# Re-timing of the first value projection, the expert-key load and the expert-key norm stages within the attention plan

A Trainium2 kernel in raw Bass, reviewed for correctness before it was run.

## The reference

~~~python
import numpy as np
import jax
import jax.numpy as jnp
def _softmax(x, axis=-1):
    return jax.nn.softmax(x, axis=axis)
def _gelu(x):
    return jax.nn.gelu(x, approximate=True)
def _silu(x):
    return jax.nn.silu(x)
def _sigmoid(x):
    return jax.nn.sigmoid(x)
def _layernorm(x, axis=-1, eps=1e-05):
    m = jnp.mean(x, axis=axis, keepdims=True)
    v = jnp.var(x, axis=axis, keepdims=True)
    return (x - m) / jnp.sqrt(v + eps)
def _scatter_add(tgt, idx, src, axis=0):
    return tgt.at[idx].add(src)
def _segment_sum(src, seg, n):
    return jax.ops.segment_sum(src, seg, n)
kernel_name = 'mk_seq_postln_d1_jaxref_r8_bb4353'
def setup_inputs(seed: int=0):
    np.random.seed(seed)
    _w = jnp.asarray
    def _L0_attn_setup():
        import jax, jax.numpy as jnp
        import numpy as np
        HEADS = 16
        KV_HEADS = 4
        DIM_HEAD = 128
        DIM = 256
        ROPE_BASE = 10000.0
        def rotate_half(t):
            t1, t2 = jnp.split(t, 2, axis=-1)
            return jnp.concatenate((-t2, t1), axis=-1)
        def apply_rotary(t, cos, sin):
            return t * cos + rotate_half(t) * sin
        key = jax.random.key(seed)
        ks = jax.random.split(key, 6)
        b, n = (4, 128)
        s = 1.0 / np.sqrt(DIM)
        x = jax.random.normal(ks[0], (b, n, DIM), dtype=jnp.float32)
        Wq = jax.random.normal(ks[1], (DIM, HEADS * DIM_HEAD), dtype=jnp.float32) * s
        Wk = jax.random.normal(ks[2], (DIM, KV_HEADS * DIM_HEAD), dtype=jnp.float32) * s
        Wv = jax.random.normal(ks[3], (DIM, KV_HEADS * DIM_HEAD), dtype=jnp.float32) * s
        Wo = jax.random.normal(ks[4], (HEADS * DIM_HEAD, DIM), dtype=jnp.float32) * s
        head_scale = 1.0 + 0.02 * jax.random.normal(ks[5], (1, HEADS, 1, 1), dtype=jnp.float32)
        return {'x': x, 'Wq': Wq, 'Wk': Wk, 'Wv': Wv, 'Wo': Wo, 'head_scale': head_scale}
    _L0_attn_in = _L0_attn_setup()
    def _L0_ffn_setup():
        import jax, jax.numpy as jnp
        import numpy as np
        LN_EPS = 1e-05
        L2_EPS = 1e-12
        def _l2norm(v, axis):
            n = jnp.sqrt(jnp.sum(v * v, axis=axis, keepdims=True))
            return v / jnp.maximum(n, L2_EPS)
        key = jax.random.key(seed)
        ks = jax.random.split(key, 4)
        B, N, D, E, S, H = (8, 256, 256, 16, 128, 64)
        x = jax.random.normal(ks[0], (B, N, D), dtype=jnp.float32)
        mu = jax.random.normal(ks[1], (D, E, S), dtype=jnp.float32) / np.sqrt(D)
        W1 = jax.random.normal(ks[2], (E, D, H), dtype=jnp.float32) * np.sqrt(2.0 / D)
        W2 = jax.random.normal(ks[3], (E, H, D), dtype=jnp.float32) * np.sqrt(2.0 / (H + D))
        return {'x': x, 'gamma': jnp.ones((D,), jnp.float32), 'beta': jnp.zeros((D,), jnp.float32), 'mu': mu, 'scale': jnp.ones((1,), jnp.float32), 'W1': W1, 'b1': jnp.zeros((E, H), jnp.float32), 'W2': W2, 'b2': jnp.zeros((E, D), jnp.float32)}
    _L0_ffn_in = _L0_ffn_setup()
    _d = {'L0_attn_x': _L0_attn_in['x'], 'L0_attn_Wq': _L0_attn_in['Wq'], 'L0_attn_Wk': _L0_attn_in['Wk'], 'L0_attn_Wv': _L0_attn_in['Wv'], 'L0_attn_Wo': _L0_attn_in['Wo'], 'L0_attn_head_scale': _L0_attn_in['head_scale'], 'L0_ffn_gamma': _L0_ffn_in['gamma'], 'L0_ffn_beta': _L0_ffn_in['beta'], 'L0_ffn_mu': _L0_ffn_in['mu'], 'L0_ffn_scale': _L0_ffn_in['scale'], 'L0_ffn_W1': _L0_ffn_in['W1'], 'L0_ffn_b1': _L0_ffn_in['b1'], 'L0_ffn_W2': _L0_ffn_in['W2'], 'L0_ffn_b2': _L0_ffn_in['b2']}
    _x0 = _d['L0_attn_x']
    _d['L0_attn_x'] = jax.random.normal(jax.random.fold_in(jax.random.key(seed), 1), (2, 1024, 256), dtype=_x0.dtype)
    del _x0
    return _d
def reference(L0_attn_x, L0_attn_Wq, L0_attn_Wk, L0_attn_Wv, L0_attn_Wo, L0_attn_head_scale, L0_ffn_gamma, L0_ffn_beta, L0_ffn_mu, L0_ffn_scale, L0_ffn_W1, L0_ffn_b1, L0_ffn_W2, L0_ffn_b2):
    def _L0_attn_ref(x, Wq, Wk, Wv, Wo, head_scale):
        import jax, jax.numpy as jnp
        import numpy as np
        HEADS = 16
        KV_HEADS = 4
        DIM_HEAD = 128
        DIM = 256
        ROPE_BASE = 10000.0
        def rotate_half(t):
            t1, t2 = jnp.split(t, 2, axis=-1)
            return jnp.concatenate((-t2, t1), axis=-1)
        def apply_rotary(t, cos, sin):
            return t * cos + rotate_half(t) * sin
        b, n, _ = x.shape
        q = (x @ Wq).reshape(b, n, HEADS, DIM_HEAD).transpose(0, 2, 1, 3)
        k = (x @ Wk).reshape(b, n, KV_HEADS, DIM_HEAD).transpose(0, 2, 1, 3)
        v = (x @ Wv).reshape(b, n, KV_HEADS, DIM_HEAD).transpose(0, 2, 1, 3)
        inv_freq = 1.0 / ROPE_BASE ** (jnp.arange(0, DIM_HEAD, 2, dtype=jnp.float32) / DIM_HEAD)
        freqs = jnp.arange(n, dtype=jnp.float32)[:, None] * inv_freq[None, :]
        emb = jnp.concatenate((freqs, freqs), axis=-1)
        cos, sin = (jnp.cos(emb), jnp.sin(emb))
        q = apply_rotary(q, cos, sin)
        k = apply_rotary(k, cos, sin)
        rep = HEADS // KV_HEADS
        k = jnp.repeat(k, rep, axis=1)
        v = jnp.repeat(v, rep, axis=1)
        scale = 1.0 / jnp.sqrt(jnp.array(DIM_HEAD, dtype=x.dtype))
        scores = jnp.einsum('bhid,bhjd->bhij', q, k) * scale
        causal = jnp.tril(jnp.ones((n, n), dtype=bool))
        scores = jnp.where(causal, scores, jnp.finfo(scores.dtype).min)
        attn = jax.nn.softmax(scores, axis=-1)
        out = jnp.einsum('bhij,bhjd->bhid', attn, v)
        out = out * head_scale
        out = out.transpose(0, 2, 1, 3).reshape(b, n, HEADS * DIM_HEAD)
        return out @ Wo
    def _L0_ffn_ref(x, gamma, beta, mu, scale, W1, b1, W2, b2):
        import jax, jax.numpy as jnp
        import numpy as np
        LN_EPS = 1e-05
        L2_EPS = 1e-12
        def _l2norm(v, axis):
            n = jnp.sqrt(jnp.sum(v * v, axis=axis, keepdims=True))
            return v / jnp.maximum(n, L2_EPS)
        B, N, D = x.shape
        _, E, S = mu.shape
        mean = jnp.mean(x, axis=-1, keepdims=True)
        var = jnp.mean(jnp.square(x - mean), axis=-1, keepdims=True)
        x_ln = (x - mean) / jnp.sqrt(var + LN_EPS) * gamma + beta
        x_n = _l2norm(x_ln, -1) * scale
        mu_n = _l2norm(mu, 0)
        logits = jnp.einsum('bnd,des->bnes', x_n, mu_n)
        dispatch = jax.nn.softmax(logits, axis=1)
        combine = jax.nn.softmax(logits.reshape(B, N, E * S), axis=-1)
        slot_in = jnp.einsum('bnd,bnes->besd', x_ln, dispatch)
        h = jax.nn.gelu(jnp.einsum('besd,edh->besh', slot_in, W1) + b1[None, :, None, :], approximate=False)
        slot_out = jnp.einsum('besh,ehd->besd', h, W2) + b2[None, :, None, :]
        out = jnp.einsum('bsd,bns->bnd', slot_out.reshape(B, E * S, D), combine)
        return out
    x = L0_attn_x
    x = _layernorm(x + _L0_attn_ref(x, L0_attn_Wq, L0_attn_Wk, L0_attn_Wv, L0_attn_Wo, L0_attn_head_scale), axis=-1)
    x = _layernorm(x + _L0_ffn_ref(x, L0_ffn_gamma, L0_ffn_beta, L0_ffn_mu, L0_ffn_scale, L0_ffn_W1, L0_ffn_b1, L0_ffn_W2, L0_ffn_b2), axis=-1)
    return x
_drawn_inputs = setup_inputs
def setup_inputs(seed=0):
    import zlib
    import numpy as np
    out = dict(_drawn_inputs(seed))
    spreads = {'L0_ffn_gamma': (1.0, 0.6),
     'L0_ffn_beta': (0.0, 0.711),
     'L0_ffn_b1': (0.0, 0.8),
     'L0_ffn_b2': (0.0, 0.318)}
    factors = {'L0_attn_head_scale': 8.0, 'L0_ffn_mu': 8.0, 'L0_ffn_W1': 3.228, 'L0_ffn_W2': 2.916}
    for name, (base, spread) in spreads.items():
        noise = np.random.default_rng([zlib.crc32(name.encode()), seed]).standard_normal(out[name].shape)
        drawn = base * np.exp(spread * noise) if base else spread * noise
        out[name] = jnp.asarray(drawn.astype(out[name].dtype))
    for name, factor in factors.items():
        out[name] = (out[name] * factor).astype(out[name].dtype)
    return out
~~~

## The kernel before

This version passed the check below.

Parts that the change does not touch are left out, as marked.

~~~python
from collections import Counter
from contextlib import ExitStack
import concourse.bass as bass
import numpy as np
from concourse import mybir
F32 = mybir.dt.float32
F32R = mybir.dt.float32r
BF16 = mybir.dt.bfloat16
ALU = mybir.AluOpType
ACT = mybir.ActivationFunctionType
AX_X = mybir.AxisListType.X
P = 128
BANK = 512
LN_EPS = 1e-5
L2_EPS = 1e-12
HIDDEN = -(2.0 ** 120)
PARTS = ((0, 0), (0, 1), (1, 0))
def plan_attention(sequences, heads, groups):
    plan, deferred, later = [], [], []
    total, share = sequences * heads, heads // groups
    tiles = [(w, p) for w in range(4) for p in range(w + 1)]
    flow = [(H, w, p) for H in range(total) for w, p in tiles]
    def settle():
        plan.extend(deferred)
        deferred[:] = later
        later.clear()
    def weights(who, n):
        plan.append((f"load_q{n % 2}" if who == "q" else f"load_{who}", n))
        if who == "k":
            plan.append(("scale_k", n))
        plan.extend([("weights_hi", who, n), ("weights_lo", who, n)])
    def out_weights(H):
        plan.extend([(kind, H) for kind in ("load_o", "scale_out", "out_hi", "out_lo")])
    def rope(who, n):
        plan.append(("project", who, n))
        deferred.extend([(kind, who, n) for kind in ("take", "swap", "times_cos", "times_sin", "rope_add")])
    def split_rope(who, n):
        plan.extend([("rope_hi", who, n), ("rope_lo", who, n)])
    def top(H, i):
        plan.extend([("scores", H, i), ("max", H, i)])
        deferred.append(("exp", H, i))
    def weigh(H, w, p):
        plan.append(("weigh", H, w, p))
        if p == w:
            deferred.extend([("invert", H, w), ("mixed_hi", H, w), ("mixed_lo", H, w)])
    def output(H, *ws):
        plan.extend([("output", H, w) for w in ws])
        plan.extend([("add_output", H, w) for w in ws])
    def turn_x(b, c):
        plan.extend([("turn_x", b, c), ("xT_hi", b, c), ("xT_lo", b, c)])
    def values(m, half):
        plan.append(("project_v", m, half))
        plan.extend([(kind, G, half) for kind in ("v_hi", "v_lo") for G in (2 * m, 2 * m + 1)])
    weights("k", 0)
    weights("q", 0)
    plan.append(("load_tables",))
    weights("v", 0)
    weights("q", 1)
    turn_x(0, 0)
    turn_x(0, 1)
    def pieces(*places):
        for who, half in places:
            plan.extend([(kind, who, half) for kind in ("near", "far", "join", "part_hi", "part_lo")])
    plan.extend([("first", who, half) for half in range(2) for who in ("k", "q")])
    pieces(("k", 0), ("q", 0))
    pieces(("k", 1))
    for i in range(2):
        plan.extend([("scores", 0, i), ("max", 0, i), ("exp", 0, i)])
    pieces(("q", 1))
    values(0, 0)
    rope("q", 1)
    weights("q", 2)
    out_weights(0)
    settle()
    for i in range(2, 6):
        top(0, i)
        settle()
    def early(H, n):
        pairs, first = 4, heads
        calm = (3, 4, 5, 8, 9, 10, 11, 13)
        if H in calm:
            i = calm.index(H)
            if n == 0:
                plan.extend([("mu_squares", i), ("mu_fold", i)])
            if n == 9:
                plan.extend([("mu_sums", i), ("mu_taken", i)])
        if H == 14 and n == 0:
            plan.append(("mu_norms",))
        if H == 14 and n == 3:
            plan.append(("mu_inv",))
        r = H - first
        if r == 0 and 5 <= n < 9:
            plan.extend([("row_stats", 2 * (n - 5)), ("row_stats", 2 * (n - 5) + 1)])
        if r == 0 and n == 9:
            plan.extend([("row_vary",), ("row_std_1",)])
        if r == 1 and n == 2:
            plan.extend([("row_inv_1",), ("row_std_2",)])
        if r == 1 and n == 4:
            plan.append(("row_inv_2",))
        if 2 <= r < 2 + pairs:
            j = r - 2
            if n == 0:
                plan.append(("row_centre", j))
            if n == 2:
                plan.append(("row_gamma", j))
            if n == 5:
                plan.extend([("row_beta", j), ("row_normal", j)])
            if n == 9:
                plan.append(("row_squares", j))
        if r == 6 and n == 2:
            plan.append(("row_length",))
        if r == 6 and n == 4:
            plan.append(("row_scale",))
        if r in (8, 10, 11, 12):
            j = (8, 10, 11, 12).index(r)
            if n == 0:
                plan.append(("row_unit", j))
            if n == 9:
                plan.extend([("turn_unit", j), ("unit_hi", j), ("unit_lo", j)])
    for step, (H, w, p) in enumerate(flow):
        n = step % len(tiles)
        following, ahead = H + 1 < total, H + 2 < total
        G, place = H // share, H % share
        group_ahead = G + 1 < sequences * groups
        if n == (0 if H else 4) and group_ahead:
            if place == 0:
                weights("k", G + 1)
            if place == 2 and G % 2:
                weights("v", (G + 1) // 2)
        if n == 2 and H + 3 < total:
            weights("q", H + 3)
        if n == 4 and following:
            out_weights(H + 1)
        if H == 0 and n == 2 and sequences > 1:
            plan.append(("load_x", 1))
        plan.append(("turn_exps", H, w, p))
        plan.extend([("exps_hi", H, w, p), ("exps_lo", H, w, p)])
        if step >= 2:
            weigh(*flow[step - 2])
        if n != 1:
            settle()
        if n == 0:
            top(H, 6)
            if H == 0:
                values(0, 1)
        if n == 1:
            if H == 0:
                split_rope("q", 1)
            if ahead:
                rope("q", H + 2)
            settle()
        if n == 2 and H:
            output(H - 1, 2, 3)
        if n == 3:
            top(H, 7)
        if following:
            for i in {4: (2, 3), 5: (0, 1), 7: (4,), 8: (5,)}.get(n, ()):
                top(H + 1, i)
        if n == 6:
            output(H, 0, 1)
        if n == 9 and group_ahead:
            if place == 1:
                rope("k", G + 1)
            if place >= 2 and G % 2:
                values((G + 1) // 2, place - 2)
        if n == 7 and ahead:
            split_rope("q", H + 2)
        if n == 6 and group_ahead and place == 2:
            split_rope("k", G + 1)
        if H in (0, 12) and n == 9 and sequences > 1:
            turn_x(1, H // 12)
        early(H, n)
    weigh(*flow[-2])
    weigh(*flow[-1])
    settle()
    settle()
    output(total - 1, 2, 3)
    return plan
PENDING = []
def attention(*stage):
    PENDING.append(stage)
def attend(shared, gamma_d, beta_d, row_scale_d, nc, y_sb, slot_vectors, mu_loaded, mu_d, x_d, wq_d, wk_d, wv_d, wo_d, head_scale_d, cos_d, sin_d, ident_d, hidden_d):
    B, N, D = x_d.shape
    DH = P
    HEADS = wq_d.shape[1] // DH
    GROUPS = wk_d.shape[1] // DH
    SHARE = HEADS // GROUPS
    TILES = N // P
    KT = D // P
    SCALE = DH ** -0.5
    PAIR = 2 * P
    assert TILES == 8 and KT == 2 and B == 2 and HEADS == 16
    E, S = mu_d.shape[1:]
    plan = plan_attention(B, HEADS, GROUPS)
    kinds, at = {}, {}
    for item in plan:
        at[item] = kinds.get(item[0], 0)
        kinds[item[0]] = at[item] + 1
    def count(kind, *which):
        return at[(kind, *which)] + 1
    HELD = 2
    QUERIES = 2
    LINES = 3
    BANKS = {"turn_x": 2, "mu_sums": 1, "turn_unit": 1, "first": 1, "project": 2, "project_v": 2, "output": 1}
    def banks_of(item):
        return (2 if item[2] >= 4 else 1) if item[0] == "scores" else BANKS[item[0]]
    ring_at, ring_before, held, place = {}, {}, {}, 0
    for item in plan:
        if item[0] == "scores" or item[0] in BANKS:
            n = banks_of(item)
            place = (place + n - 1) // n * n % 4
            ring_at[item] = place
            ring_before[item] = list(dict.fromkeys(held[k] for k in range(place, place + n) if k in held))
            for k in range(place, place + n):
                held[k] = item
            place += n
    flow = [item[1:] for item in plan if item[0] == "turn_exps"]
    flow_at = {tile: n for n, tile in enumerate(flow)}
    windows = [item[1:] for item in plan if item[0] == "output"]
    window_at = {window: n for n, window in enumerate(windows)}
    takes = [item[1:] for item in plan if item[0] == "take"]
    ropes = [item[1:] for item in plan if item[0] == "rope_add"]
    with ExitStack() as ctx:
        def sb(name, shape, dt=F32):
            return ctx.enter_context(nc.sbuf_tensor(name, shape, dt))
        def psum(name, shape, dt=F32):
            return ctx.enter_context(nc.psum_tensor(name, shape, dt))
        def sem(name):
            return ctx.enter_context(nc.semaphore(name))
        xT = (shared["xT"], sb("xT_1", [P, 2, KT, N], F32R))
        rows, units, ident, gamma, beta = (
            shared[name] for name in ("rows", "units", "ident", "gamma", "beta"))
        norms, inv_mu, ffn_scale = (shared[name] for name in ("norms", "inv_mu", "scale"))
        qT = sb("qT", [P, QUERIES, 2, N], F32R)
        kT = sb("kT", [P, 2, 2, N], F32R)
        taken = sb("taken", [P, N])
        v_parts = sb("v_parts", [P, LINES, 2, N], F32R)
        exps = [sb(f"exps{w}", [P, 2, (w + 1) * PAIR]) for w in range(4)]
        exp_parts = sb("exp_parts", [P, HELD, 2, BANK], F32R)
        mixed = sb("mixed", [P, 2, 2, PAIR], F32R)
        cos_sb = sb("cos_sb", [P, N])
        sin_sb = sb("sin_sb", [P, N])
        rotated = sb("rotated", [P, N])
        cos_part = sb("cos_part", [P, 2, N])
        raw_kv = sb("raw_kv", [P, KT, PAIR])
        raw_q = sb("raw_q", [P, KT, DH])
        raw_o = sb("raw_o", [P, D])
        wkv_sb = sb("wkv_sb", [P, 2, KT, PAIR], F32R)
        wq_sb = sb("wq_sb", [P, 2, KT, DH], F32R)
        wo_sb = sb("wo_sb", [P, 2, 2, D], F32R)
        hidden = sb("hidden", [P, N])
        head_scale = sb("head_scale", [P, HEADS])
        unit = sb("unit", [P, 2])
        neg_max = sb("neg_max", [P, 2, TILES])
        row_sum = sb("row_sum", [P, 2, TILES])
        inv_sum = sb("inv_sum", [P, 2, TILES])
        bn = sb("bn", [P, 2, 6])
        mean_var = sb("mean_var", [P, TILES, 2])
        row_std = sb("row_std", [P, TILES])
        row_inv_1 = sb("row_inv_1", [P, TILES])
        row_inv_2 = sb("row_inv_2", [P, TILES])
        row_inv_12 = sb("row_inv_12", [P, TILES])
        row_off_1 = sb("row_off_1", [P, TILES])
        row_off_12 = sb("row_off_12", [P, TILES])
        row_sq = sb("row_sq", [P, TILES])
        row_factor = sb("row_factor", [P, TILES])
        ring = psum("ring", [P, 4 * BANK])
        turned = psum("turned", [P, 2, BANK])
        mix = psum("mix", [P, 2, BANK])
        done = {kind: sem(f"{kind}_done") for kind in kinds}
        row_consts_loaded, dve_step, normal_done = sem("row_consts_loaded"), sem("dve_step"), sem("normalised")
        ident_loaded, hidden_loaded, consts_ready, unit_ready, head_scale_loaded = (
            sem("ident_loaded"), sem("hidden_loaded"), sem("consts_ready"), sem("unit_ready"), sem("head_scale_loaded"))
        x_loaded = [sem(f"x{b}_loaded") for b in range(B)]
        def wait_stage(engine, kind, *which):
            if (kind, *which) in at:
                engine.wait_ge(done[kind], count(kind, *which))
        def ring_cols(item, start, width):
            lo = ring_at[item] * BANK + start
            return ring[:, lo:lo + width]
        def sequence(who, n):
            return n // (HEADS if who == "q" else GROUPS)
        def weights_at(who, n):
            if (who, n) == ("q", 1):
                return wo_sb[:, 0, :, :].rearrange("p a (c d) -> p a c d", c=KT)
            if (who, n) == ("v", 0):
                return mixed
            return {"q": wq_sb, "k": wkv_sb[:, :, :, 0:DH], "v": wkv_sb}[who]
        def score_tile(i, tile):
            return tile.rearrange("p (a b) -> p a b", a=2)[:, :, 0:(i + 1) * P // 2]
        def columns(who, n):
            width = PAIR if who == "v" else DH
            first = n * width % ((HEADS if who == "q" else GROUPS) * DH)
            return slice(first, first + width)
        def values_tile(m, half, G):
            tile = ring_cols(("project_v", m, half), 0, N).rearrange("p (t g d) -> p g t d", g=2, d=DH)
            return tile[:, G % 2]
        def values_part(G, half, part):
            return v_parts[:, G % LINES, part, half * BANK:(half + 1) * BANK].rearrange("p (t d) -> p t d", d=DH)
        def column(one, like):
            return one.rearrange("p (a b) -> p a b", b=1).broadcast_to(list(like.shape))
        def row_of(t):
            return y_sb[:, t, :]
        def mu_chunk(i):
            return slot_vectors[:, :, 2 * i * S:2 * (i + 1) * S]
        def width_of(w, p):
            return 3 * P if p == w else 4 * P
        x_rows = x_d.rearrange("b (t p) d -> b p t d", p=P)
        wq_cols = wq_d.rearrange("(t c) n -> c t n", c=P)
        wk_cols = wk_d.rearrange("(t c) n -> c t n", c=P)
        wv_cols = wv_d.rearrange("(t c) n -> c t n", c=P)
        wo_rows = wo_d.rearrange("(h d) n -> d h n", d=DH)
        block = ctx.enter_context(nc.Block())
        @block.sync
        def _(sp):
            sp.dma_start(ident[:, :], ident_d).then_inc(ident_loaded, 16)
            sp.dma_start(y_sb[:, 0:TILES, :], x_rows[0]).then_inc(x_loaded[0], 16)
            for kind, *which in plan:
                if kind == "load_tables":
                    sp.dma_start(cos_sb[:, :], cos_d).then_inc(done[kind], 16)
                    sp.dma_start(sin_sb[:, :], sin_d).then_inc(done[kind], 16)
                if kind == "load_x":
                    (b,) = which
                    sp.dma_start(y_sb[:, b * TILES:(b + 1) * TILES, :], x_rows[b]).then_inc(x_loaded[b], 16)
                if kind == "load_k":
                    (n,) = which
                    if n > 1 and n % 2:
                        wait_stage(sp, "weights_lo", "v", n // 2)
                    else:
                        wait_stage(sp, "weights_lo", *(("k", n - 1) if n != 1 else ("v", 0)))
                    sp.dma_start(raw_kv[:, :, 0:DH], wk_cols[:, :, columns("k", n)]).then_inc(done[kind], 16)
                if kind == "load_v":
                    (n,) = which
                    wait_stage(sp, "weights_lo", "k", 2 * n)
                    sp.dma_start(raw_kv[:, :, :], wv_cols[:, :, columns("v", n)]).then_inc(done[kind], 16)
                if kind in ("load_q0", "load_q1"):
                    (n,) = which
                    wait_stage(sp, "weights_lo", "q", n - 1)
                    sp.dma_start(raw_q[:, :, :], wq_cols[:, :, columns("q", n)]).then_inc(done[kind], 16)
                if kind == "swap":
                    sp.wait_ge(done["take"], count("take", *which))
                    if count(kind, *which) > 1:
                        sp.wait_ge(done["rope_add"], count(kind, *which) - 1)
                    else:
                        sp.wait_ge(done["join"], 4)
                    sp.dma_start(rotated[0:64, :], taken[64:128, :]).then_inc(done[kind], 16)
                    sp.dma_start(rotated[64:128, :], taken[0:64, :]).then_inc(done[kind], 16)
                if kind == "load_o":
                    (H,) = which
                    wait_stage(sp, "out_lo", H - 1)
                    sp.dma_start(raw_o[:, :], wo_rows[:, H % HEADS, :]).then_inc(done[kind], 16)
                if kind == "turn_exps" and tuple(which) == (2, 0, 0):
                    sp.dma_start(slot_vectors[:, :, :], mu_d.rearrange("(c p) e s -> p c (e s)", p=P)).then_inc(mu_loaded, 16)
                    sp.dma_start(gamma[:, :], gamma_d.rearrange("(a d) -> a d", a=1).broadcast_to([P, D])).then_inc(row_consts_loaded, 16)
                    sp.dma_start(beta[:, :], beta_d.rearrange("(a d) -> a d", a=1).broadcast_to([P, D])).then_inc(row_consts_loaded, 16)
                    sp.dma_start(ffn_scale[:, :], row_scale_d.rearrange("(a d) -> a d", a=1).broadcast_to([P, 1])).then_inc(row_consts_loaded, 16)
        @block.tensor
        def _(pe):
            pe.wait_ge(ident_loaded, 16)
            def free_ring(item):
                for kind, *which in ring_before[item]:
                    if kind == "turn_x":
                        pe.wait_ge(done["xT_lo"], count("xT_lo", *which))
                    if kind == "first":
                        pe.wait_ge(done["far"], count("far", *which))
                    if kind == "project":
                        pe.wait_ge(done["take"], count("take", *which))
                    if kind == "project_v":
                        m, half = which
                        pe.wait_ge(done["v_lo"], count("v_lo", 2 * m + 1, half))
                    if kind == "scores":
                        pe.wait_ge(done["exp"], count("exp", *which))
                    if kind == "output":
                        pe.wait_ge(done["add_output"], count("add_output", *which))
                    if kind == "mu_sums":
                        pe.wait_ge(done["mu_taken"], count("mu_taken", *which))
                    if kind == "turn_unit":
                        pe.wait_ge(done["unit_lo"], count("unit_lo", *which))
            for item in plan:
                kind, *which = item
                if kind == "mu_sums":
                    (i,) = which
                    pe.wait_ge(done["mu_fold"], i + 1)
                    pe.wait_ge(unit_ready, 2)
                    free_ring(item)
                    for k in range(2):
                        last = nc.tensor.matmul(ring_cols(item, k, 1), units[:, 0, k * S:(k + 1) * S], unit[:, 0:1], start=True, stop=True)
                    last.then_inc(done[kind], 1)
                if kind == "turn_unit":
                    (j,) = which
                    pe.wait_ge(done["row_unit"], j + 1)
                    free_ring(item)
                    for t in range(2):
                        for c in range(KT):
                            last = nc.tensor.transpose(ring_cols(item, (2 * c + t) * P, P), units[:, t, c * P:(c + 1) * P], ident[:, :])
                    last.then_inc(done[kind], 1)
                if kind == "turn_x":
                    b, c = which
                    pe.wait_ge(x_loaded[b], 16)
                    free_ring(item)
                    for t in range(TILES):
                        last = nc.tensor.transpose(ring_cols(item, t * P, P), y_sb[:, b * TILES + t, c * P:(c + 1) * P], ident[:, :])
                    last.then_inc(done[kind], 1)
                if kind == "first":
                    who, half = which
                    w = weights_at(who, 0)
                    pe.wait_ge(done["weights_lo"], count("weights_lo", who, 0))
                    pe.wait_ge(done["xT_lo"], count("xT_lo", 0, KT - 1))
                    free_ring(item)
                    passes = [(c, a, m) for c in range(KT) for a, m in PARTS]
                    for k, (c, a, m) in enumerate(passes):
                        last = nc.tensor.matmul(ring_cols(item, 0, BANK), w[:, a, c, :], xT[0][:, m, c, half * BANK:(half + 1) * BANK],
                                                start=k == 0, stop=k == len(passes) - 1)
                    last.then_inc(done[kind], 1)
                if kind == "project":
                    who, n = which
                    w = weights_at(who, n)
                    b = sequence(who, n)
                    pe.wait_ge(done["weights_lo"], count("weights_lo", who, n))
                    pe.wait_ge(done["xT_lo"], count("xT_lo", b, KT - 1))
                    free_ring(item)
                    passes = [(c, a, m) for c in range(KT) for a, m in PARTS]
                    for half in range(N // BANK):
                        for k, (c, a, m) in enumerate(passes):
                            last = nc.tensor.matmul(ring_cols(item, half * BANK, BANK), w[:, a, c, :],
                                                    xT[b][:, m, c, half * BANK:(half + 1) * BANK],
                                                    start=k == 0, stop=k == len(passes) - 1)
                    last.then_inc(done[kind], 1)
                if kind == "project_v":
                    m, half = which
                    w, b = weights_at("v", m), 2 * m // GROUPS
                    pe.wait_ge(done["weights_lo"], count("weights_lo", "v", m))
                    pe.wait_ge(done["xT_lo"], count("xT_lo", b, KT - 1))
                    free_ring(item)
                    passes = [(c, a, m) for c in range(KT) for a, m in PARTS]
                    for t in range(TILES // 2):
                        rows_t = slice((half * TILES // 2 + t) * P, (half * TILES // 2 + t + 1) * P)
                        for k, (c, a, m) in enumerate(passes):
                            last = nc.tensor.matmul(ring_cols(item, t * PAIR, PAIR), xT[b][:, a, c, rows_t], w[:, m, c, :],
                                                    start=k == 0, stop=k == len(passes) - 1)
                    last.then_inc(done[kind], 1)
                if kind == "scores":
                    H, i = which
                    G = H // SHARE
                    if H == 0:
                        pe.wait_ge(done["part_lo"], count("part_lo", "q", i // 4))
                    elif i in (0, 2):
                        pe.wait_ge(done["rope_lo"], count("rope_lo", "q", H))
                        if G:
                            pe.wait_ge(done["rope_lo"], count("rope_lo", "k", G))
                    free_ring(item)
                    width = (i + 1) * P
                    piece = width if i < 4 else width // 2
                    for half in range(width // piece):
                        for k, (a, m) in enumerate(PARTS):
                            last = nc.tensor.matmul(ring_cols(item, half * BANK, piece), qT[:, H % QUERIES, a, i * P:(i + 1) * P],
                                                    kT[:, G % 2, m, half * piece:(half + 1) * piece], start=k == 0, stop=k == 2)
                    last.then_inc(done[kind], 1)
                if kind == "turn_exps":
                    H, w, p = which
                    n = flow_at[tuple(which)]
                    pe.wait_ge(done["exp"], count("exp", H, 2 * w + 1))
                    if n >= 2:
                        pe.wait_ge(done["exps_lo"], n - 1)
                    bank = turned[:, n % 2, :]
                    j = 2 * p
                    blocks = [(0, j), (1, j), (1, j + 1)] if p == w else [(0, j), (1, j), (0, j + 1), (1, j + 1)]
                    for k, (i, j) in enumerate(blocks):
                        last = nc.tensor.transpose(bank[:, k * P:(k + 1) * P], exps[w][:, i, j * P:(j + 1) * P], ident[:, :])
                    last.then_inc(done[kind], 1)
                if kind == "weigh":
                    H, w, p = which
                    n, G, window = flow_at[tuple(which)], H // SHARE, window_at[H, w]
                    pe.wait_ge(done["exps_lo"], n + 1)
                    if p == 0:
                        if window >= 2:
                            pe.wait_ge(done["mixed_lo"], window - 1)
                        if w in (0, 2):
                            pe.wait_ge(done["v_lo"], count("v_lo", G, w // 2))
                    for half in range(2):
                        j = 2 * p + half
                        alone = p == w and half == 1
                        out = mix[:, window % 2, P:PAIR] if alone else mix[:, window % 2, 0:PAIR]
                        cols = slice(PAIR, 3 * P) if alone else slice(half * PAIR, (half + 1) * PAIR)
                        for k, (a, m) in enumerate(PARTS):
                            last = nc.tensor.matmul(out, v_parts[:, G % LINES, a, j * P:(j + 1) * P], exp_parts[:, n % HELD, m, cols],
                                                    start=j == 0 and k == 0, stop=alone and k == 2)
                    last.then_inc(done[kind], 1)
                if kind == "output":
                    H, w = which
                    window = window_at[H, w]
                    pe.wait_ge(done["mixed_lo"], window + 1)
                    pe.wait_ge(done["out_lo"], count("out_lo", H))
                    free_ring(item)
                    for t in range(2):
                        for k, (a, m) in enumerate(PARTS):
                            last = nc.tensor.matmul(ring_cols(item, t * D, D), mixed[:, window % 2, a, t * P:(t + 1) * P], wo_sb[:, H % 2, m, :],
                                                    start=k == 0, stop=k == 2)
                    last.then_inc(done[kind], 1)
        @block.scalar
        def _(act):
            act.dma_start(hidden[:, N - P:N], hidden_d).then_inc(hidden_loaded, 16)
            act.dma_start(head_scale[:, :], head_scale_d.rearrange("a h b c -> (a b c) h").broadcast_to([P, HEADS])
                          ).then_inc(head_scale_loaded, 16)
            for kind, *which in plan:
                if kind == "mu_squares":
                    (i,) = which
                    act.wait_ge(mu_loaded, 16)
                    if i:
                        act.wait_ge(done["mu_sums"], i)
                    nc.scalar.activation(units[:, :, :], mu_chunk(i), ACT.Square).then_inc(done[kind], 1)
                if kind == "mu_norms":
                    act.wait_ge(done["mu_taken"], E // 2)
                    nc.scalar.activation(norms[:, :], norms[:, :], ACT.Sqrt).then_inc(done[kind], 1)
                if kind == "row_std_1":
                    act.wait_ge(done["row_vary"], 1)
                    nc.scalar.activation(row_std[:, :], row_std[:, :], ACT.Sqrt).then_inc(done[kind], 1)
                if kind == "row_std_2":
                    act.wait_ge(done["row_inv_1"], 1)
                    nc.scalar.activation(row_std[:, :], row_std[:, :], ACT.Sqrt).then_inc(done[kind], 1)
                if kind == "row_centre":
                    (j,) = which
                    act.wait_ge(done["row_inv_2"], 1)
                    for t in (2 * j, 2 * j + 1):
                        last = nc.scalar.activation(rows[:, t, :], row_of(t), ACT.Identity, bias=row_off_12[:, t:t + 1],
                                                    scale=row_inv_12[:, t:t + 1])
                    last.then_inc(done[kind], 1)
                if kind == "row_normal":
                    (j,) = which
                    act.wait_ge(done["row_centre"], j + 1)
                    for t in (2 * j, 2 * j + 1):
                        nc.scalar.activation(row_of(t), row_of(t), ACT.Identity, bias=row_off_1[:, t:t + 1],
# ... lines 533 to 590 left out
                if kind == "exp":
                    H, i = which
                    w = i // 2
                    act.wait_ge(done["max"], count("max", H, i))
                    wait_stage(act, "turn_exps", H - 1, w, w)
                    wait_stage(act, "invert", H - 2, w)
                    tile, dst = ring_cols(("scores", H, i), 0, (i + 1) * P if i < 4 else N), exps[w][:, i % 2, 0:(i + 1) * P]
# ... lines 598 to 602 left out
                if kind == "exps_hi":
                    H, w, p = which
                    n = flow_at[tuple(which)]
                    act.wait_ge(done["turn_exps"], n + 1)
                    if n >= HELD:
                        act.wait_ge(done["weigh"], n + 1 - HELD)
# ... lines 609 to 618 left out
        def _(dve):
# ... lines 620 to 630 left out
            for kind, *which in plan:
# ... lines 632 to 725 left out
                if kind == "exps_lo":
                    H, w, p = which
                    n = flow_at[tuple(which)]
                    dve.wait_ge(done["exps_hi"], n + 1)
                    nc.vector.tensor_tensor(exp_parts[:, n % HELD, 1, 0:width_of(w, p)], turned[:, n % 2, 0:width_of(w, p)],
# ... lines 731 to 1001 left out
def soft_experts(nc, y_sb, raw_mu, mu_loaded, gamma_d, beta_d, mu_d, scale_d, w1_d, b1_d, w2_d, b2_d, ident_d, out_d):
    B, N, D = out_d.shape
    _, E, S = mu_d.shape
    with ExitStack() as keep:
        def stay(name, shape, dt=F32):
            return keep.enter_context(nc.sbuf_tensor(name, shape, dt))
# ... lines 1008 to 1012 left out
def experts(nc, shared, y_sb, raw_mu, mu_loaded, mu_d, w1_d, b1_d, w2_d, b2_d, out_d):
    B, N, D = out_d.shape
    _, E, S = mu_d.shape
    H = w1_d.shape[2]
    TILES = N // P
    KT = D // P
    ES = E * S
    UNIT = 4
    UNITS = B * E // UNIT
    PER = E // UNIT
    WIDE = D + 2
# ... lines 1024 to 1031 left out
    SMALL = ("gather", "hidden", "output")
    TURNED = ("turn", "turn_unit", "peaks", "wide", "wide_inverse")
# ... lines 1034 to 1037 left out
    with ExitStack() as ctx:
        def sb(name, shape, dt=F32):
            return ctx.enter_context(nc.sbuf_tensor(f"ffn_{name}", shape, dt))
        def psum(name, shape, dt=F32):
            return ctx.enter_context(nc.psum_tensor(f"ffn_{name}", shape, dt))
        def sem(name):
            return ctx.enter_context(nc.semaphore(f"ffn_{name}"))
# ... lines 1045 to 1655 left out
_INS = ["L0_attn_x", "L0_attn_Wq", "L0_attn_Wk", "L0_attn_Wv", "L0_attn_Wo", "L0_attn_head_scale", "L0_ffn_gamma",
        "L0_ffn_beta", "L0_ffn_mu", "L0_ffn_scale", "L0_ffn_W1", "L0_ffn_b1", "L0_ffn_W2", "L0_ffn_b2"]
_OUTS = [((2, 1024, 256), "float32")]
# ... lines 1659 to 1667 left out
def program(nc, x, wq, wk, wv, wo, head_scale, gamma, beta, mu, scale, w1, b1, w2, b2, cos, sin, ident, hidden, out):
    B, N, D = x.shape
    with (nc.sbuf_tensor("y_sb", [P, B * N // P, D], F32) as y_sb,
          nc.sbuf_tensor("exps_and_mu", [P, D // P, mu.shape[1] * mu.shape[2]], F32) as exps, nc.semaphore("mu_loaded") as mu_loaded):
        attention(nc, y_sb, exps, mu_loaded, mu, x, wq, wk, wv, wo, head_scale, cos, sin, ident, hidden)
        soft_experts(nc, y_sb, exps, mu_loaded, gamma, beta, mu, scale, w1, b1, w2, b2, ident, out)
def kernel(**inputs):
# ... lines 1675 to 1680 left out
    for name in _INS:
        a = _np.ascontiguousarray(inputs[name])
        arrays[f"in_{name}_dram"] = a
        args.append(nc.dram_tensor(f"in_{name}_dram", a.shape, _mybir.dt.from_np(a.dtype), kind="ExternalInput").ap())
    for name, a in constants(1024, 128).items():
        arrays[f"{name}_dram"] = a
        args.append(nc.dram_tensor(f"{name}_dram", a.shape, _mybir.dt.from_np(a.dtype), kind="ExternalInput").ap())
    for i, (shape, dtype) in enumerate(_OUTS):
        dt = _mybir.dt.from_np(_np.dtype(dtype))
        args.append(nc.dram_tensor(f"out_{i}_dram", shape, dt, kind="ExternalOutput").ap())
    program(nc, *args)
    r = _run(nc, [arrays], core_ids=[0])
    got = tuple(r.results[0][f"out_{i}_dram"] for i in range(len(_OUTS)))
    return got[0]
~~~

## The change

The change spreads side work more evenly over the attention schedule. The second half of the first value projection moves from the first exponential tile of head 0 to the third, which shortens the path to the first weighted sums. The `mu` load and the row constants start one head earlier. The eight chunks of `mu` squares use heads 2, 3, 4, 8 to 11 and 16, with the square root and the inverse in head 17.

~~~diff
--- before.py
+++ after.py
@@ -76,18 +76,18 @@
         top(0, i)
         settle()
     def early(H, n):
         pairs, first = 4, heads
-        calm = (3, 4, 5, 8, 9, 10, 11, 13)
+        calm = (2, 3, 4, 8, 9, 10, 11, 16)
         if H in calm:
             i = calm.index(H)
             if n == 0:
                 plan.extend([("mu_squares", i), ("mu_fold", i)])
             if n == 9:
                 plan.extend([("mu_sums", i), ("mu_taken", i)])
-        if H == 14 and n == 0:
+        if H == 17 and n == 0:
             plan.append(("mu_norms",))
-        if H == 14 and n == 3:
+        if H == 17 and n == 3:
             plan.append(("mu_inv",))
         r = H - first
         if r == 0 and 5 <= n < 9:
             plan.extend([("row_stats", 2 * (n - 5)), ("row_stats", 2 * (n - 5) + 1)])
@@ -140,10 +140,10 @@
         if n != 1:
             settle()
         if n == 0:
             top(H, 6)
-            if H == 0:
-                values(0, 1)
+        if H == 0 and n == 2:
+            values(0, 1)
         if n == 1:
             if H == 0:
                 split_rope("q", 1)
             if ahead:
@@ -348,9 +348,9 @@
                 if kind == "load_o":
                     (H,) = which
                     wait_stage(sp, "out_lo", H - 1)
                     sp.dma_start(raw_o[:, :], wo_rows[:, H % HEADS, :]).then_inc(done[kind], 16)
-                if kind == "turn_exps" and tuple(which) == (2, 0, 0):
+                if kind == "turn_exps" and tuple(which) == (1, 0, 0):
                     sp.dma_start(slot_vectors[:, :, :], mu_d.rearrange("(c p) e s -> p c (e s)", p=P)).then_inc(mu_loaded, 16)
                     sp.dma_start(gamma[:, :], gamma_d.rearrange("(a d) -> a d", a=1).broadcast_to([P, D])).then_inc(row_consts_loaded, 16)
                     sp.dma_start(beta[:, :], beta_d.rearrange("(a d) -> a d", a=1).broadcast_to([P, D])).then_inc(row_consts_loaded, 16)
                     sp.dma_start(ffn_scale[:, :], row_scale_d.rearrange("(a d) -> a d", a=1).broadcast_to([P, 1])).then_inc(row_consts_loaded, 16)
~~~

## The check

The check is the build for the chip, then a run in the instruction-level simulator with its race detector on. The run must end, and the outputs must be finite and agree with the reference within bounds. The ways it can end:

A. it passes
B. a data race: two accesses to the same memory (SBUF, PSUM or DRAM) that nothing orders, a PSUM bank conflict among them
C. a semaphore race: a wait that different increments can meet, or an increment or clear that is not ordered with a wait and can change what the wait sees
D. deadlock or hang: instructions wait on each other for ever, whether the build finds the cycle, the simulator stops, or the run times out
E. NaN or inf turns up in an output or on the way
F. wrong values: finite, but they differ from the reference by more than the check allows
G. a read of memory that was never written or still holds another tile's data, or an access out of bounds
H. the build refuses the kernel: no space, an operand or instruction that the hardware rules do not allow, or a check of the builder such as low-precision accumulation
I. the chip stops the program with an error

## The review, before the run

**`mixed` as the home of the first value weights (highest risk).** `weights_at` returns `mixed` for `("v", 0)`. Both `project_v(0,0)` and `project_v(0,1)` therefore read `w[:, m, c, :]` straight out of `mixed`. The same tensor receives the attention result in `mixed_hi` and `mixed_lo`. Every `project_v(0, *)` matmul must finish before the first `mixed_hi`.

Before the change, `values(0, 1)` sat at head 0, n = 0. PE ran `project_v(0,1)` ahead of `weigh(0,0,0)`, which comes at step 2 (`if step >= 2: weigh(*flow[step - 2])`). `mixed_hi(0,0)` has to wait for that `weigh`. Matmuls complete in program order (the Trainium skill, "TensorE: Matmul & The Clock Gate"), so the wait also covered the projection.

After the change, step 2 of head 0 puts these items in the plan:
- `turn_exps(0,1,1)`, `exps_hi`, `exps_lo`;
- `weigh(0,0,0)`, which has p == w and so defers `invert`, `mixed_hi` and `mixed_lo` for (0,0);
- `settle()`, since n != 1, which emits those three;
- only then `values(0, 1)`, that is `project_v(0,1)`.

PE now runs `weigh(0,0,0)` and then `project_v(0,1)`. The `weigh` increment releases `mixed_hi(0,0)` while the projection is still ahead. The first `output` items are (0,0) and (0,1), so window (0,0) has index 0. `mixed_hi` then writes `mixed[:, 0, 0, :]`, which as weights is the high part of contraction chunk 0. `mixed_lo` writes `mixed[:, 0, 1, :]`, the high part of chunk 1. All four row tiles of `project_v(0,1)` read both slices.

The projection's own waits are `weights_lo`, `xT_lo` and the ring, and none orders it against `mixed_hi`. An explicit `project_v` wait inside the `mixed_hi` body, which is not shown, would close this. The old order did not need one.

**Would such a hidden wait deadlock?** No. `scores(0,6)` takes ring banks 0 and 1, `project q 2` takes 2 and 3, and `project_v(0,1)` takes 0 and 1. Its ring wait is `exp(0,6)`, settled at n = 1, ahead of `mixed_hi`. With a hidden wait the version would run.

**Ring.** `scores(0,7)` then takes banks 2 and 3 and waits for `take(q,2)`, which is earlier in the plan. `ring_at` and `ring_before` are recomputed from the plan, and `free_ring` covers all eight ring kinds. Safe.

**`v_parts`.** `weigh(0,2,0)` comes at step 5 and waits for `count("v_lo", 0, 1)`. The order of the `v_lo` items is unchanged. Safe.

**`mu` load.** The DMA is issued at `turn_exps(1,0,0)`. The first `mu_squares` is at head 2 and waits `mu_loaded` for 16. No earlier use of `slot_vectors` is visible, and the old load had no wait of its own either. Safe on the visible code.

**`units`.** `mu_squares(i)` waits for `mu_sums` i, and `mu_sums` waits for `mu_fold` i+1. There are still eight chunks, with the last `mu_taken` at head 16, n = 9. `row_unit` first runs at head 24. If the hidden `row_squares` used `units` as scratch, it would start at head 18. Safe.

**`norms`.** `mu_norms` waits for `E // 2` = 8 `mu_taken` increments, all earlier in the plan. `mu_inv` follows three tiles later. The row statistics use separate tensors.

**`dve_step`.** `mu_inv` now falls between `row_inv_1` and `row_inv_2`. Fixed literal counts would break here, while a running count would not. This is a minor doubt.

**Shapes, space and dtypes.** No allocation or operand changes, so a build refusal or uninitialised read is unlikely. If the race went unreported, the second half of V for groups 0 and 1 could be finite but wrong.

The least trusted place is `if H == 0 and n == 2: values(0, 1)` after `settle()`, against the reuse of `mixed`.

A 0.14, B 0.73, C 0.02, D 0.03, E 0.01, F 0.05, G 0.01, H 0.005, I 0.005.

Forecast: B

## The result

The version failed with a data race.

~~~text
RaceCondition: Single-core race (core 0)
READ(mixed) without proper synchronization with prior op WRITE(mixed) which is Activation instruction #24, but this READ is only synchronized with Activation instructions through #21.
Prior Instruction I-8322 : ACT Activation wait:S[weigh_done]>=1 out=[dt.float32r@mixed_set:[[1024, 128], [1, 256]]] in=[dt.float32@mix_set:[[1024, 128], [1, 256]], 0, 1, 0] func=ActivationFunctionType.Copy  update:S[mixed_hi_done]++1
Current Instruction I-548 :  PE Matmult wait:S[exp_done]>=7 out=[dt.float32@ring_set:[[2048, 128], [1, 256]]] in=[dt.float32r@mixed_set:[[1024, 128], [1, 256]], dt.float32r@xT_set+512:[[4096, 128], [1, 128]]] start_tensor_calc=True stop_tensor_calc=False tile_size=(128, 128) tile_position=(0, 0) 
~~~

## The repair

A later version passed the same check. Against the failing version:

~~~diff
--- before.py
+++ after.py
@@ -278,19 +278,19 @@
         def ring_cols(item, start, width):
             lo = ring_at[item] * BANK + start
             return ring[:, lo:lo + width]
         def sequence(who, n):
             return n // (HEADS if who == "q" else GROUPS)
         def weights_at(who, n):
             if (who, n) == ("q", 1):
                 return wo_sb[:, 0, :, :].rearrange("p a (c d) -> p a c d", c=KT)
             if (who, n) == ("v", 0):
-                return mixed
+                return v_parts[:, 2, :, 0:KT * PAIR].rearrange("p a (c d) -> p a c d", c=KT)
             return {"q": wq_sb, "k": wkv_sb[:, :, :, 0:DH], "v": wkv_sb}[who]
         def score_tile(i, tile):
             return tile.rearrange("p (a b) -> p a b", a=2)[:, :, 0:(i + 1) * P // 2]
         def columns(who, n):
             width = PAIR if who == "v" else DH
             first = n * width % ((HEADS if who == "q" else GROUPS) * DH)
             return slice(first, first + width)
         def values_tile(m, half, G):
             tile = ring_cols(("project_v", m, half), 0, N).rearrange("p (t g d) -> p g t d", g=2, d=DH)
~~~

## Why

The moved lines `if H == 0 and n == 2:` and `values(0, 1)` cause the fault. They act together with `weights_at`, whose `if (who, n) == ("v", 0):` branch ends in `return mixed`. Until `project_v(0,1)` has run, `mixed` is still a weight buffer. It is also where attention results are stored.

At step 2 of head 0 the plan runs as follows.
- After the `weights("q", 3)` items and `load_x`, `turn_exps(0,1,1)` and its two splits come.
- `weigh(0,0,0)` follows from `weigh(*flow[step - 2])`. Here p == w, so `invert`, `mixed_hi` and `mixed_lo` of window (0,0) are deferred.
- `settle()` emits those three.
- Only then does `values(0, 1)` append `project_v(0,1)`.

On PE, `weigh(0,0,0)` therefore comes before `project_v(0,1)`. The write's printed wait is `S[weigh_done]>=1`, and the tool lists the write before the read, so it does not wait for the projection.

The tool message matches item by item.
- **The read.** Its operand `xT_set+512` is `rows_t` for half = 1, t = 0: (4 + 0) * 128 = 512, with a = 0 and c = 0. `start_tensor_calc=True` marks k = 0. So it is the first matmul of `project_v(0,1)`, reading `mixed[:, 0, 0, :]`.
- **Its wait.** `exp_done>=7` is the ring wait. The ring gives `scores(0,6)` banks 0 and 1, `project q 2` banks 2 and 3, and `project_v(0,1)` banks 0 and 1 again. `exp(0,6)` is the seventh `exp`. It is emitted at n = 1, earlier on ACT than `mixed_hi(0,0)`, so this wait cannot cover the write.
- **The write.** `mixed_set` at offset 0, 256 wide, updating `mixed_hi_done`, is `mixed_hi` of window 0. Those are the same 256 columns.

The tool lists the write as the prior operation, so in the simulated order the copy came before this read. The order the code needs is the opposite one. Before the change, `project_v(0,1)` stood at n = 0, ahead of `weigh(0,0,0)` on PE. The `weigh` wait then covered it through PE's program order.

The repair is one line. It puts the first value weights in `v_parts[:, 2, :, 0:KT * PAIR]`, seen as `p a c d`. The shape is [128, 2, 2, 256] in F32R, the same as `mixed`. The weights and the attention results no longer share bytes, so this removes the fault and does not merely quiet the check.

Line 2 of `v_parts` is free at that time, as far as the printed code shows. Groups 0 and 1 use lines 0 and 1. Group 2 is the first with `G % LINES` equal to 2, and its projections are planned at heads 6 and 7, n = 9. On PE those come after `project_v(0,1)`. Whether `v_hi` of group 2 waits for its own projection cannot be read here, since its body is left out above; the passing run agrees with such a wait.

The later position of `values(0, 1)` stays. The new `calm` heads, `mu_norms`, `mu_inv` and the earlier `mu` load also stay, and none of them has a part in the fault.

A wait in `mixed_hi` for `project_v_done` of 2 before window (0,0) should also work (not run). A wait in the other direction, PE on `mixed_hi_done`, would order this pair but would feed attention results to the projection as weights (not run).

The evidence does not show the numerical damage. It also does not show whether `mixed_lo`, which writes `mixed[:, 0, 1, :]`, would have been reported next.

## On a chip

The fault can do harm on a chip: the copy into `mixed` can land before or during `project_v(0,1)`, and the second half of V for groups 0 and 1 of the first sequence would then be computed at least partly from attention results. This rests on the code and on the Trainium skill ("Trainium Architecture — The Big Picture"), which states that engines run independently and that unsynchronised access to shared memory is a real hazard; no chip run is shown.

## The review in hindsight

The review was right in letter, place and mechanism. The deciding step was to note that `weights_at` returns `mixed` for the first value weights, and then to lay out step 2 of head 0 item by item. That gave "The `weigh` increment releases `mixed_hi(0,0)` while the projection is still ahead."

It named the overwritten slice, `mixed[:, 0, 0, :]`, and the projection's ring wait, `exp(0,6)`. Both appear in the tool message. It also explained why the old order was safe without an explicit wait, which is what the move took away.

Its remaining doubt was a possible `project_v` wait in the `mixed_hi` body, which is left out above. The message closes that doubt: it lists the write as the operation before the read, so the write did not wait for this projection. No real flaw stands out.

## What to carry to other kernels

When an instruction moves later in a schedule, list every buffer it reads and find the next writer of each, including buffers lent under another name. Check whether that writer was held back by a semaphore tied to the moved reader, or only by the semaphore of another instruction that came after the reader on the reader's engine. If it was only program order, and the reader now comes after that instruction, the move needs something new that orders the writer after the moved reader, such as a wait on it, or separate storage whose next writer is itself ordered after the reader. When a checker reports a read after a write, decide first which order the data needs.
